# A change to a kernel

A Trainium2 kernel in raw Bass. Each change is traced through the code before it is run; then its result is given, and at the end why.

## The inputs

From the reference program:

~~~python
kernel_name = 'mk_sandwich_d1_jaxref_r8_04eed4'
_drawn_inputs = setup_inputs
def setup_inputs(seed: int=0):
    np.random.seed(seed)
    _w = jnp.asarray
    def _L0_attn_setup():
        import jax, jax.numpy as jnp
        import numpy as np
        D_MODEL = 128
        NUM_HEADS = 16
        D_K = D_MODEL // NUM_HEADS
        B, S = (4, 256)
        key = jax.random.key(seed)
        k1, k2, k3 = jax.random.split(key, 3)
        x = jax.random.normal(k1, (B, S, D_MODEL), dtype=jnp.float32)
        w_qkv = jax.random.normal(k2, (3, NUM_HEADS, D_K, D_MODEL), dtype=jnp.float32) / np.sqrt(D_MODEL)
        w_o = jax.random.normal(k3, (D_MODEL, D_MODEL), dtype=jnp.float32) / np.sqrt(D_MODEL)
        return {'x': x, 'w_qkv': w_qkv, 'w_o': w_o}
    _L0_attn_in = _L0_attn_setup()
    def _L0_ffn_setup():
        import jax, jax.numpy as jnp
        import numpy as np
        D_MODEL = 128
        DEPTH = 8
        M = 2 ** DEPTH
        N_INTERNAL = M - 1
        B, T = (8, 512)
        def _leaf_probs(gate):
            BT = gate.shape[0]
            lp = jnp.ones((BT, M), dtype=gate.dtype)
            for level in range(DEPTH):
                n = 2 ** level
                half = M // (2 * n)
                g = gate[:, n - 1:2 * n - 1]
                f = jnp.stack([1.0 - g, g], axis=-1)
                f = jnp.broadcast_to(f[..., None], (BT, n, 2, half))
                lp = lp * f.reshape(BT, M)
            return lp
        key = jax.random.key(seed)
        ks = jax.random.split(key, 7)
        x = jax.random.normal(ks[0], (B, T, D_MODEL), dtype=jnp.float32)
        Wq = jax.random.normal(ks[1], (D_MODEL, D_MODEL), dtype=jnp.float32) * 0.02
        routers = jax.random.normal(ks[2], (N_INTERNAL, D_MODEL), dtype=jnp.float32) * 0.02
        leaf_keys = jax.random.normal(ks[3], (M, D_MODEL), dtype=jnp.float32) * 0.02
        leaf_values = jax.random.normal(ks[4], (M, D_MODEL), dtype=jnp.float32) * 0.02
        Wout_w = jax.random.normal(ks[5], (D_MODEL, D_MODEL), dtype=jnp.float32) * 0.02
        Wout_b = jax.random.normal(ks[6], (D_MODEL,), dtype=jnp.float32) * 0.02
        return {'x': x, 'Wq': Wq, 'routers': routers, 'leaf_keys': leaf_keys, 'leaf_values': leaf_values, 'Wout_w': Wout_w, 'Wout_b': Wout_b}
    _L0_ffn_in = _L0_ffn_setup()
    _d = {'L0_attn_x': _L0_attn_in['x'], 'L0_attn_w_qkv': _L0_attn_in['w_qkv'], 'L0_attn_w_o': _L0_attn_in['w_o'], 'L0_ffn_Wq': _L0_ffn_in['Wq'], 'L0_ffn_routers': _L0_ffn_in['routers'], 'L0_ffn_leaf_keys': _L0_ffn_in['leaf_keys'], 'L0_ffn_leaf_values': _L0_ffn_in['leaf_values'], 'L0_ffn_Wout_w': _L0_ffn_in['Wout_w'], 'L0_ffn_Wout_b': _L0_ffn_in['Wout_b']}
    _x0 = _d['L0_attn_x']
    _d['L0_attn_x'] = jax.random.normal(jax.random.fold_in(jax.random.key(seed), 1), (32, 256, 128), dtype=_x0.dtype)
    del _x0
    return _d
def setup_inputs(seed=0):
    import zlib
    import numpy as np
    out = dict(_drawn_inputs(seed))
    spreads = {}
    factors = {'L0_ffn_Wq': 8.0,
     'L0_ffn_routers': 8.0,
     'L0_ffn_leaf_values': 7.314,
     'L0_ffn_Wout_w': 7.051}
    for name, (base, spread) in spreads.items():
        noise = np.random.default_rng([zlib.crc32(name.encode()), seed]).standard_normal(out[name].shape)
        drawn = base * np.exp(spread * noise) if base else spread * noise
        out[name] = jnp.asarray(drawn.astype(out[name].dtype))
    for name, factor in factors.items():
        out[name] = (out[name] * factor).astype(out[name].dtype)
    return out
~~~

## The kernel

This version passes the check below. Parts that the changes do not touch are left out, as marked.

~~~python
from contextlib import ExitStack
import numpy as np
import concourse.bass as bass
from concourse import mybir
ALU = mybir.AluOpType
ACT = mybir.ActivationFunctionType
AX_X = mybir.AxisListType.X
F32 = mybir.dt.float32
BF16 = mybir.dt.bfloat16
BATCHES, SEQ, D = 32, 256, 128
HEADS, DK = 16, 8
TILE = 128
PAIRS = HEADS // 2
LEVELS = 8
NODES = 2**LEVELS - 1
GATES = NODES + 1
HALF = 2 ** (LEVELS - 1)
# ... lines 18 to 20 left out
STACK = len(PARTS) * 2 * DK
MROWS = 3
BANK = 512
UNITS = 12
# ... lines 25 to 31 stand in the diff
T_MAX = 27
J_M, T_MROWS = 40, 41
T_EXP = 46
T_CAUSAL0, T_CAUSAL1 = 47, 48
T_PV = 51
# ... lines 37 to 43 stand in the diff
J_LPT, J_RET = 85, 95
T_LN4_STATS, T_LN4_NORM, T_OUT, T_STORE = 96, 98, 99, 100
MISC_JOBS = (J_XT, J_QK, J_V, J_M, J_O[0], J_O[1], J_OT, J_Y, J_X1T, J_Z, J_LPT, J_RET)
LAST = T_STORE // SLOTS
# ... lines 48 to 51 left out
class Batch:
    def __init__(self, turn, at):
# ... lines 54 to 57 left out
        self.two, self.four = at % 2, at % 4
    def has(self, back):
        return self.least >= back
    def count(self, per, plus):
        return self.turn * (TURN * per) + (self.at * per + plus)
    def turns_of(self, ring, per, back=0):
        return self.turn * (TURN // ring * per) + ((self.at - back) // ring + 1) * per
# ... lines 65 to 68 left out
    def batch(self, slot, time):
        if (time - slot) % SLOTS:
            return None
        b = Batch(self.turn, self.at - (time - slot) // SLOTS)
        return b if b.live else None
# ... lines 74 to 81 left out
def sandwich_kernel(nc, x, w_qkv, w_o, Wq, routers, leaf_keys, leaf_values, Wout_w, Wout_b, out):
    x_v = x.rearrange("b (t p) d -> b p t d", p=TILE)
    out_v = out.rearrange("b (t p) d -> b p t d", p=TILE)
    with ExitStack() as ctx:
        def sb(name, shape, dt=F32):
            return ctx.enter_context(nc.sbuf_tensor(name, shape, dt))
        def sem(name):
            return ctx.enter_context(nc.semaphore(name))
        misc = [ctx.enter_context(nc.psum_tensor(f"misc{i}", [128, BANK], F32)) for i in range(2)]
        smax = [ctx.enter_context(nc.psum_tensor(f"smax{i}", [128, BANK], F32)) for i in range(2)]
        sexp = [ctx.enter_context(nc.psum_tensor(f"sexp{i}", [128, BANK], F32)) for i in range(2)]
# ... lines 93 to 98 left out
        eps = sb("eps", [128, 2])
        zero2 = sb("zero2", [128, 2])
        wraw = sb("wraw", [128, 9, 128])
        wT = sb("wT", [128, 9, 128])
        rraw = sb("rraw", [127, 128])
        rT = sb("rT", [128, GATES])
        wqk = sb("wqk", [128, 2, 128])
# ... lines 106 to 112 stand in the diff
        biasb = sb("biasb", [128, 128], BF16)
        xin = [sb(f"xin{i}", [128, 2, 128]) for i in range(2)]
        xn = [sb(f"xn{i}", [128, 2, 128]) for i in range(2)]
        xT = [sb(f"xT{i}", [128, 256]) for i in range(2)]
        parts = [sb(f"parts{i}", [128, 6, 256], BF16) for i in range(2)]
        rest = [sb(f"rest{i}", [128, 2, 256]) for i in range(2)]
        qsec = [sb(f"qsec{i}", [128, 3, 2, 256], BF16) for i in range(2)]
# ... lines 120 to 122 left out
        mx = [sb(f"mx{i}", [128, HEADS, 2]) for i in range(2)]
        mrest = [sb(f"mrest{i}", [32, 128]) for i in range(2)]
        mparts = [sb(f"mparts{i}", [32, 3, 128], BF16) for i in range(2)]
        probs = [sb(f"probs{i}", [128, UNITS, BANK]) for i in range(2)]
        oraw = [sb(f"oraw{i}", [128, 2, BANK]) for i in range(2)]
        rden = [sb(f"rden{i}", [128, 2, HEADS]) for i in range(2)]
        onorm = [sb(f"onorm{i}", [128, 2, HEADS, DK]) for i in range(2)]
        oT = [sb(f"oT{i}", [128, 256]) for i in range(2)]
        y = [sb(f"y{i}", [128, 2, 128]) for i in range(2)]
        yn = [sb(f"yn{i}", [128, 2, 128]) for i in range(2)]
        xres = [sb(f"xres{i}", [128, 2, 128]) for i in range(2)]
        x1 = [sb(f"x1{i}", [128, 2, 128]) for i in range(4)]
        x1n = [sb(f"x1n{i}", [128, 2, 128]) for i in range(2)]
        x1T = [sb(f"x1T{i}", [128, 256]) for i in range(2)]
        u = [sb(f"u{i}", [128, 2, GATES]) for i in range(2)]
        tree = [sb(f"tree{i}", [128, 2, 256]) for i in range(2)]
        right = [sb(f"right{i}", [128, 2, HALF]) for i in range(2)]
        lpT = [sb(f"lpT{i}", [128, 2, 2, 128]) for i in range(2)]
        ret = [sb(f"ret{i}", [128, 2, 128]) for i in range(2)]
        retn = [sb(f"retn{i}", [128, 2, 128]) for i in range(2)]
        outb = [sb(f"outb{i}", [128, 2, 128]) for i in range(2)]
        stats = [[sb(f"stats{k}_{i}", [128, 2, 6]) for i in range(2)] for k in range(4)]
# ... lines 145 to 150 stand in the diff
        bias_loaded = sem("bias_loaded")
        bias_placed = sem("bias_placed")
        zeroed = sem("zeroed")
        const_ready = sem("const_ready")
        vset = sem("vset")
        w_turned = sem("w_turned")
# ... lines 157 to 162 stand in the diff
        x_loaded = [sem(f"x_loaded{i}") for i in range(2)]
        xres_loaded = [sem(f"xres_loaded{i}") for i in range(2)]
        stacked = [sem(f"stacked{i}") for i in range(4)]
        mrows_in = [sem(f"mrows_in{i}") for i in range(2)]
        stored = [sem(f"stored{i}") for i in range(2)]
        stats_done = [sem(f"stats_done{k}") for k in range(4)]
        mv_ready = [sem(f"mv_ready{k}") for k in range(4)]
        rstd_step = [sem(f"rstd_step{k}") for k in range(4)]
        xn_ready = sem("xn_ready")
        xT_ps = sem("xT_ps")
# ... lines 173 to 178 left out
        lo_ready = sem("lo_ready")
        qsec_ready = sem("qsec_ready")
        v_ready = sem("v_ready")
        smax_ps = sem("smax_ps")
        max_done = sem("max_done")
        m_ps = sem("m_ps")
        m_step = sem("m_step")
# ... lines 186 to 191 left out
        rden_ready = sem("rden_ready")
        onorm_ready = sem("onorm_ready")
        oT_ps = sem("oT_ps")
        oT_ready = sem("oT_ready")
        y_ps = sem("y_ps")
        y_ready = sem("y_ready")
        yn_ready = sem("yn_ready")
        x1_ready = sem("x1_ready")
        x1n_ready = sem("x1n_ready")
        x1T_ps = sem("x1T_ps")
        x1T_ready = sem("x1T_ready")
        z_ps = sem("z_ps")
        u_ready = sem("u_ready")
        tree_step = sem("tree_step")
        lpT_ps = sem("lpT_ps")
        lpT_ready = sem("lpT_ready")
        ret_ps = sem("ret_ps")
        ret_ready = sem("ret_ready")
        retn_ready = sem("retn_ready")
        out_ready = sem("out_ready")
        TREE = 2 * (LEVELS - 1) + 1
        w_src = [w_qkv[i].rearrange("h k m -> (h k) m") for i in range(3)] + [
            w_o, Wout_w, Wq, routers[0:128, :], leaf_values[0:128, :], leaf_values[128:256, :]]
        W_Q, W_K, W_V, W_O, W_OUT, W_FQ, W_R0, W_L0, W_L1 = range(9)
        block = ctx.enter_context(nc.Block())
        @block.sync
        def _(sp):
# ... lines 219 to 224 left out
            for st in steps(sp):
                for slot in range(SLOTS):
# ... lines 227 to 232 left out
                    if b:
                        if b.has(4):
                            sp.wait_ge(sexp_ps, b.count(UNITS, -3 * UNITS))
                        for j, (_, part) in enumerate(PARTS):
# ... lines 237 to 242 left out
                            sp.dma_start(kd[b.four][16 * j:16 * j + 16, :, :],
                                         parts[b.two][:, 5 - part, :]).then_inc(stacked[b.four], 16)
                        sp.wait_ge(qsec_ready, b.count(2, 2))
                        for j, (part, _) in enumerate(PARTS):
                            sp.dma_start(qs[b.four][16 * j:16 * j + 16, :, :, :].rearrange("p h s t -> p h (s t)"),
                                         qsec[b.two][:, part, :, :].rearrange("p s t -> p (s t)")
                                         ).then_inc(stacked[b.four], 16)
                    b = st.batch(slot, T_MROWS)
                    if b:
                        sp.wait_ge(m_step, b.count(4, 4))
                        for j in range(MROWS):
                            sp.dma_start(qs[b.four][STACK + j:STACK + j + 1, :, :, :].rearrange("p h s t -> p (h s t)"),
                                         mparts[b.two][:, j, :]).then_inc(mrows_in[b.two], 16)
                    b = st.batch(slot, T_RELOAD)
                    if b:
                        if b.has(2):
# ... lines 259 to 267 left out
        def _(pool):
# ... lines 269 to 273 left out
            nc.gpsimd.memset(eps[:, :], EPS).then_inc(zeroed, 1)
# ... lines 275 to 277 left out
                                    base=0, pattern=[[-1, 128]], channel_multiplier=1).then_inc(const_ready, 1)
            nc.gpsimd.affine_select(out=identb[:, :], in_=identb[:, :], compare_op=ALU.not_equal, fill=1.0,
                                    base=0, pattern=[[-1, 128]], channel_multiplier=1).then_inc(const_ready, 1)
            nc.gpsimd.affine_select(out=mask[:, :], in_=mask[:, :], compare_op=ALU.is_ge, fill=MASKED,
# ... lines 282 to 296 stand in the diff
                    pool.wait_ge(step, b.count(4, 3))
                    nc.gpsimd.tensor_tensor(nmr[k][two][:, :], zero2[:, :], mr[k][two][:, :],
                                            ALU.subtract).then_inc(step, 1)
# ... lines 300 to 303 left out
                                        pattern=[[0, 4], [1, 128]], channel_multiplier=-1
                                        ).then_inc(causal_done, 1)
            for st in steps(pool):
# ... lines 307 to 313 stand in the diff
                        nc.gpsimd.tensor_tensor(parts[b.two][:, 2:4, :], rest[b.two][:, :, :],
                                                parts[b.two][:, 1:5:3, :], ALU.subtract).then_inc(lo_ready, 1)
                    for g in range(4):
# ... lines 317 to 320 left out
                        b = st.batch(slot, T_CAUSAL1 + 3 * g)
                        if b:
                            causal(b, 3 * g + 3, probs[b.two][:, 3 * g + 2, :].rearrange(
# ... lines 324 to 330 stand in the diff
                        pool.wait_ge(xres_loaded[b.two], b.turns_of(2, 16))
                        nc.gpsimd.tensor_tensor(x1[b.four][:, :, :], xres[b.two][:, :, :], yn[b.two][:, :, :],
# ... lines 333 to 342 stand in the diff
                        if b.has(2):
                            pool.wait_ge(stored[b.two], b.turns_of(2, 16, 2))
                        nc.gpsimd.tensor_tensor(outb[b.two][:, :, :], x1[b.four][:, :, :], retn[b.two][:, :, :],
                                                ALU.add).then_inc(out_ready, 1)
        @block.scalar
        def _(act):
            def copy(dst, src):
                return nc.scalar.activation(dst, src, ACT.Copy)
            act.wait_ge(w_turned, 1)
            copy(wT[:, W_V, :], misc[0][:, 256:384]).then_inc(w_copied, 1)
            for j in (W_Q, W_K):
                copy(wqk[:, j, :].rearrange("p (a d h) -> p a d h", a=2, d=DK),
                     misc[0][:, 128 * j:128 * j + 128].rearrange("p (h a d) -> p a d h", a=2, d=DK)
                     ).then_inc(w_copied, 1)
            copy(wT[:, W_O, :], misc[0][:, 384:512]).then_inc(w_copied, 1)
            act.wait_ge(w_turned, 2)
            copy(rT[:, 0:128], misc[1][:, 0:128]).then_inc(w_copied, 1)
            copy(wT[:, W_L0:W_L1 + 1, :].rearrange("p a n -> p (a n)"), misc[1][:, 128:384]).then_inc(w_copied, 1)
            copy(wT[:, W_OUT, :], misc[1][:, 384:512]).then_inc(w_copied, 1)
            act.wait_ge(w_turned, 3)
# ... lines 363 to 375 stand in the diff
                        if b.has(2):
                            act.wait_ge(v_ps, b.count(1, -1))
                        copy(xT[b.two][:, :], misc[slot % 2][:, 0:256]).then_inc(xT_ready, 1)
                    b = st.batch(slot, J_QK)
                    if b:
                        act.wait_ge(qk_ps, b.count(1, 1))
                        if b.has(2):
                            act.wait_ge(stacked[(b.four + 2) % 4], b.turns_of(4, 16 * 12, 2))
                        copy(parts[b.two][:, 0::5, :], misc[slot % 2][:, :].rearrange("p (a n) -> p a n", a=2)
                             ).then_inc(hi_ready, 1)
                    b = st.batch(slot, T_QK_LOW)
                    if b:
                        act.wait_ge(rest_ready, b.count(1, 1))
                        copy(parts[b.two][:, 1:5:3, :], rest[b.two][:, :, :]).then_inc(mid_ready, 1)
                    b = st.batch(slot, J_V)
                    if b:
                        act.wait_ge(v_ps, b.count(1, 1))
                        if b.has(4):
# ... lines 394 to 396 left out
                        copy(vaug[b.four][:, :, :, 0:DK],
                             misc[slot % 2][:, 0:256].rearrange("p (t h d) -> p t h d", t=2, d=DK)
                             ).then_inc(v_ready, 1)
                    for g in (1, 3):
                        b = st.batch(slot, T_PV + 3 * g)
                        if b:
                            act.wait_ge(pv_ps, b.count(4, g + 1))
                            if b.has(2):
# ... lines 405 to 407 left out
                    if b:
                        act.wait_ge(oT_ps, b.count(1, 1))
                        if b.has(2):
                            act.wait_ge(y_ps, b.count(1, -1))
                        copy(oT[b.two][:, :], misc[slot % 2][:, 0:256]).then_inc(oT_ready, 1)
# ... lines 413 to 426 stand in the diff
                        if b.has(2):
                            act.wait_ge(z_ps, b.count(1, -1))
                        copy(x1T[b.two][:, :], misc[slot % 2][:, 0:256]).then_inc(x1T_ready, 1)
                    b = st.batch(slot, J_Z)
                    if b:
                        act.wait_ge(z_ps, b.count(1, 1))
                        if b.has(2):
                            act.wait_ge(tree_step, b.count(TREE, -TREE))
                        nc.scalar.activation(u[b.two][:, :, :].rearrange("p t n -> p (t n)"), misc[slot % 2][:, :],
                                             ACT.Tanh, scale=0.5).then_inc(u_ready, 1)
                    b = st.batch(slot, J_LPT)
                    if b:
                        act.wait_ge(lpT_ps, b.count(1, 1))
                        if b.has(2):
                            act.wait_ge(ret_ps, b.count(1, -1))
                        copy(lpT[b.two][:, :, :, :].rearrange("p t a n -> p (t a n)"), misc[slot % 2][:, :]
                             ).then_inc(lpT_ready, 1)
# ... lines 444 to 457 stand in the diff
                            act.wait_ge(sexp_ps, b.count(UNITS, n + 1))
                            if b.has(2):
                                act.wait_ge(pv_ps, b.count(4, -8 + n // 3 + 1))
                            nc.scalar.activation(probs[b.two][:, n, :], sexp[n % 2][:, :], ACT.Exp,
                                                 scale=float(DK) ** -0.5).then_inc(exp_done, 1)
        @block.vector
        def _(dve):
# ... lines 465 to 467 left out
            for i in range(2):
                nc.vector.memset(qsec[i][:, :, :, :], 0.0).then_inc(vset, 1)
            nc.vector.memset(biasb[:, :], 0.0).then_inc(vset, 1)
            nc.vector.memset(wg[:, NODES:GATES], 0.0).then_inc(vset, 1)
            dve.wait_ge(vset, 12)
# ... lines 473 to 516 stand in the diff
                        if b.has(2):
                            dve.wait_ge(lo_ready, b.count(1, -1))
# ... lines 519 to 600 stand in the diff
                            g, kind = n // 3, n % 3
# ... lines 602 to 616 stand in the diff
                return nc.tensor.matmul(dst, lhsT, rhs, start=start, stop=stop, skip_group_check=True)
            pe.wait_ge(const_ready, 6)
            pe.wait_ge(w_loaded, 160)
            for j in range(4):
                last = nc.tensor.transpose(misc[0][:, 128 * j:128 * j + 128], wraw[:, j, :], ident[:, :])
            last.then_inc(w_turned, 1)
            for j, w in enumerate((W_R0, W_L0, W_L1, W_OUT)):
                last = nc.tensor.transpose(misc[1][:, 128 * j:128 * j + 128], wraw[:, w, :], ident[:, :])
            last.then_inc(w_turned, 1)
            nc.tensor.transpose(smax[0][:, 0:127], rraw[:, :], ident[0:127, 0:127]).then_inc(w_turned, 1)
            pe.wait_ge(w_copied, 8)
            mm(smax[1][:, 0:NODES], wraw[:, W_FQ, :], rT[:, 0:NODES], True, True).then_inc(w_fused, 1)
            leaves = wT[:, W_L0:W_L1 + 1, :].rearrange("p a n -> p (a n)")
            mm(sexp[0][:, 0:128], leaves[:, 0::2], wT[:, W_OUT, :], True, True)
            mm(sexp[0][:, 128:256], leaves[:, 1::2], wT[:, W_OUT, :], True, True).then_inc(w_fused, 1)
# ... lines 632 to 634 left out
            def causal_mask(dst, heads):
                mm(dst, identb[:, :], mask[:, :].unsqueeze(1).broadcast_to([128, heads, 128]), True, False)
            misc_read = {J_XT: (xT_ready, 1, 1), J_QK: (rest_ready, 1, 1), J_V: (v_ready, 1, 1), J_M: (m_step, 4, 2),
                         J_O[0]: (onorm_ready, 2, 1), J_O[1]: (onorm_ready, 2, 2), J_OT: (oT_ready, 1, 1),
                         J_Y: (y_ready, 1, 1), J_X1T: (x1T_ready, 1, 1), J_Z: (u_ready, 1, 1),
                         J_LPT: (lpT_ready, 1, 1), J_RET: (ret_ready, 1, 1)}
            for st in steps(pe):
                for slot in range(SLOTS):
                    bank = misc[slot % 2]
# ... lines 644 to 652 left out
                    if b:
                        pe.wait_ge(xn_ready, b.count(2, 2))
                        for t in range(2):
                            last = nc.tensor.transpose(bank[:, 128 * t:128 * t + 128], xn[b.two][:, t, :], ident[:, :])
                        last.then_inc(xT_ps, 1)
                    b = st.batch(slot, J_QK)
                    if b:
                        pe.wait_ge(xT_ready, b.count(1, 1))
                        for j in range(2):
                            last = mm(bank[:, 256 * j:256 * j + 256], wqk[:, j, :], xT[b.two][:, :], True, True)
                        last.then_inc(qk_ps, 1)
                    b = st.batch(slot, J_V)
                    if b:
                        for t in range(2):
                            last = mm(bank[:, 128 * t:128 * t + 128], xT[b.two][:, 128 * t:128 * t + 128],
                                      wT[:, W_V, :], True, True)
                        last.then_inc(v_ps, 1)
                    b = st.batch(slot, J_M)
                    if b:
                        pe.wait_ge(max_done, b.count(UNITS, UNITS))
                        nc.tensor.transpose(bank[0:32, 0:128], mx[b.two][:, :, :].rearrange("p h t -> p (h t)"),
                                            ident[:, :]).then_inc(m_ps, 1)
                    for x in range(2):
                        b = st.batch(slot, J_O[x])
                        if b:
                            pe.wait_ge(oraw_ready, b.count(2, x + 1))
                            for t in range(2):
                                for g in range(2):
                                    last = nc.tensor.transpose(bank[:, 256 * t + 128 * g:256 * t + 128 * g + 128],
                                                               oraw[b.two][:, x, 256 * g + 128 * t:256 * g + 128 * t + 128],
                                                               ident[:, :])
                            last.then_inc(o_ps, 1)
                    b = st.batch(slot, J_OT)
                    if b:
                        pe.wait_ge(onorm_ready, b.count(2, 2))
                        for t in range(2):
                            last = nc.tensor.transpose(bank[:, 128 * t:128 * t + 128],
                                                       onorm[b.two][:, t, :, :].rearrange("p h d -> p (h d)"), ident[:, :])
                        last.then_inc(oT_ps, 1)
                    b = st.batch(slot, J_Y)
                    if b:
# ... lines 694 to 700 stand in the diff
                        pe.wait_ge(x1n_ready, b.count(2, 2))
                        for t in range(2):
                            last = nc.tensor.transpose(bank[:, 128 * t:128 * t + 128], x1n[b.two][:, t, :], ident[:, :])
                        last.then_inc(x1T_ps, 1)
                    b = st.batch(slot, J_Z)
                    if b:
                        pe.wait_ge(x1T_ready, b.count(1, 1))
                        for t in range(2):
                            last = mm(bank[:, GATES * t:GATES * t + GATES], x1T[b.two][:, 128 * t:128 * t + 128],
                                      wg[:, :], True, True)
                        last.then_inc(z_ps, 1)
                    b = st.batch(slot, J_LPT)
                    if b:
                        pe.wait_ge(tree_step, b.count(TREE, TREE))
                        for t in range(2):
                            nc.tensor.transpose(bank[:, 256 * t:256 * t + 128], tree[b.two][:, t, HALF:2 * HALF], ident[:, :])
                            last = nc.tensor.transpose(bank[:, 256 * t + 128:256 * t + 256], right[b.two][:, t, :], ident[:, :])
                        last.then_inc(lpT_ps, 1)
                    b = st.batch(slot, J_RET)
                    if b:
                        pe.wait_ge(lpT_ready, b.count(1, 1))
                        mm(bank[:, 0:256], onesb[:, :], biasb[:, :].unsqueeze(1).broadcast_to([128, 2, 128]), True, False)
                        for t in range(2):
                            mm(bank[:, 128 * t:128 * t + 128], lpT[b.two][:, t, 0, :], lva[:, :], False, False)
                            last = mm(bank[:, 128 * t:128 * t + 128], lpT[b.two][:, t, 1, :], lvb[:, :], False, True)
                        last.then_inc(ret_ps, 1)
                    for n in range(UNITS):
                        b = st.batch(slot, T_EXP + n)
                        if b:
                            g, kind = n // 3, n % 3
                            if n == 0:
                                pe.wait_ge(mrows_in[b.two], b.turns_of(2, 48))
                            if n >= 2 or b.has(1):
                                pe.wait_ge(exp_done, b.count(UNITS, n - 1))
                            S, Q, K = sexp[n % 2], qs[b.four], kd[b.four]
                            if kind < 2:
                                hp = 2 * g + kind
                                last = mm(S[:, :], K[0:STACK + MROWS, hp, 0:128],
# ... lines 739 to 745 left out
                    for n in range(UNITS):
                        b = st.batch(slot, T_MAX + n)
                        if b:
# ... lines 749 to 753 left out
                            S, Q, K = smax[n % 2], qs[b.four], kd[b.four]
# ... lines 755 to 767 left out
                    for g in range(4):
                        b = st.batch(slot, T_PV + 3 * g)
                        if b:
# ... lines 771 to 776 left out
                            O = pvps[g // 2]
# ... lines 778 to 805 left out
~~~

## The check

Each version is built for the chip and then run in the instruction-level simulator with its race detector on. The run must end, and the outputs must be finite and agree with the reference within bounds. A version can fail by a data race, a semaphore race, a deadlock, NaN or inf, wrong values, a read of memory that it has not written, or a refusal by the build. The simulator fills memory that was never written with NaN and refuses most reads of bytes that still belong to an earlier tile.

## Change 1, to the kernel above

~~~diff
--- before.py
+++ after.py
@@ -25,7 +25,7 @@
 SLOTS = 12
 TURN = 4
 T_LOAD = 0
-T_LN1_STATS, T_LN1_NORM = 6, 8
+T_LN1_STATS, T_LN1_NORM = 7, 10
 J_XT = 12
 J_QK, T_QK_REST, T_QK_LOW, T_STACK = 14, 15, 16, 18
 J_V = 15
@@ -37,7 +37,7 @@
 T_RELOAD = 60
 J_O = (58, 65)
 J_OT, J_Y = 67, 69
-T_LN2_STATS, T_LN2_NORM, T_X1 = 70, 72, 73
+T_LN2_STATS, T_LN2_NORM, T_X1 = 70, 71, 72
 T_LN3_STATS, T_LN3_NORM = 74, 76
 J_X1T, J_Z = 78, 80
 T_TREE = 81
@@ -106,7 +106,11 @@
         wg = sb("wg", [128, GATES])
         lva = sb("lva", [128, 128])
         lvb = sb("lvb", [128, 128])
-        lvd = sb("lvd", [128, 128])
+        lvd = sb("lvd", [128, 3, 128])
+        woc = sb("woc", [128, 128])
+        cstats = sb("cstats", [128, 4, 6])
+        cmean = sb("cmean", [128, 4, 2])
+        bias_c = sb("bias_c", [1, 128])
         bias0 = sb("bias0", [1, 128])
         bias_r = sb("bias_r", [1, 2, 128])
         bias_p = sb("bias_p", [1, 3, 128], BF16)
@@ -145,6 +149,8 @@
         mv = [[sb(f"mv{k}_{i}", [128, 2, 2]) for i in range(2)] for k in range(4)]
         vare = [[sb(f"vare{k}_{i}", [128, 2]) for i in range(2)] for k in range(4)]
         rstd = [[sb(f"rstd{k}_{i}", [128, 2]) for i in range(2)] for k in range(4)]
+        msq = [[sb(f"msq{k}_{i}", [128, 2]) for i in range(2)] for k in range(4)]
+        square = sb("square", [128, 2, 128])
         mr = [[sb(f"mr{k}_{i}", [128, 2]) for i in range(2)] for k in range(4)]
         nmr = [[sb(f"nmr{k}_{i}", [128, 2]) for i in range(2)] for k in range(4)]
         w_loaded = sem("w_loaded")
@@ -157,6 +163,7 @@
         w_copied = sem("w_copied")
         w_fused = sem("w_fused")
         lv_step = sem("lv_step")
+        centre_step = sem("centre_step")
         w_ready = sem("w_ready")
         bias_step = sem("bias_step")
         buffers_set = sem("buffers_set")
@@ -282,15 +289,17 @@
                                     base=0, pattern=[[-1, 128]], channel_multiplier=1).then_inc(const_ready, 1)
             nc.gpsimd.affine_select(out=onesb[:, :], in_=onesb[:, :], compare_op=ALU.is_ge, fill=1.0,
                                     base=-3, pattern=[[0, 128]], channel_multiplier=1).then_inc(const_ready, 1)
-            def rstd_of(k, b, steps_each):
+            def rstd_of(k, b):
+                two, step = b.two, rstd_step[k]
+                steps_each = 4 if k == 0 else 2
                 pool.wait_ge(mv_ready[k], b.count(2, 2))
-                two, step = b.two, rstd_step[k]
-                nc.gpsimd.tensor_tensor(vare[k][two][:, :], mv[k][two][:, :, 1], eps[:, :],
+                variance = msq[k][two][:, :] if k in (1, 3) else mv[k][two][:, :, 1]
+                nc.gpsimd.tensor_tensor(vare[k][two][:, :], variance, eps[:, :],
                                         ALU.add).then_inc(step, 1)
                 pool.wait_ge(step, b.count(steps_each, 1))
                 nc.gpsimd.tensor_tensor(rstd[k][two][:, :], vare[k][two][:, :], neghalf[:, :],
                                         ALU.pow).then_inc(step, 1)
-                if steps_each == 4:
+                if k == 0:
                     pool.wait_ge(step, b.count(4, 2))
                     nc.gpsimd.tensor_tensor(mr[k][two][:, :], mv[k][two][:, :, 0], rstd[k][two][:, :],
                                             ALU.mult).then_inc(step, 1)
@@ -307,7 +316,7 @@
                 for slot in range(SLOTS):
                     b = st.batch(slot, T_LN1_STATS)
                     if b:
-                        rstd_of(0, b, 2)
+                        rstd_of(0, b)
                     b = st.batch(slot, T_QK_LOW)
                     if b:
                         pool.wait_ge(mid_ready, b.count(1, 1))
@@ -324,7 +333,7 @@
                                 "p (h s) -> p h s", h=4))
                     b = st.batch(slot, T_LN2_STATS)
                     if b:
-                        rstd_of(1, b, 4)
+                        rstd_of(1, b)
                     b = st.batch(slot, T_X1)
                     if b:
                         pool.wait_ge(yn_ready, b.count(2, 2))
@@ -333,10 +342,10 @@
                                                 ALU.add).then_inc(x1_ready, 1)
                     b = st.batch(slot, T_LN3_STATS)
                     if b:
-                        rstd_of(2, b, 2)
+                        rstd_of(2, b)
                     b = st.batch(slot, T_LN4_STATS)
                     if b:
-                        rstd_of(3, b, 4)
+                        rstd_of(3, b)
                     b = st.batch(slot, T_OUT)
                     if b:
                         pool.wait_ge(retn_ready, b.count(2, 2))
@@ -363,13 +372,26 @@
             copy(rT[:, 128:NODES], smax[0][:, 0:127]).then_inc(w_copied, 1)
             act.wait_ge(w_fused, 1)
             copy(wg[:, 0:NODES], smax[1][:, 0:NODES]).then_inc(w_ready, 1)
-            def normalise(k, b, dst, src):
+            def mean_squares(k, b, src):
                 for t in range(2):
-                    nc.scalar.activation(dst[b.two][:, t, :], src[b.two][:, t, :], ACT.Identity,
-                                         bias=nmr[k][b.two][:, t:t + 1], scale=rstd[k][b.two][:, t:t + 1]
-                                         ).then_inc(yn_ready if k == 1 else retn_ready, 1)
+                    nc.scalar.activation(square[:, t, :], src[:, 128 * t:128 * t + 128], ACT.Square,
+                                         scale=float(D) ** -0.5, accum_out=msq[k][b.two][:, t:t + 1]
+                                         ).then_inc(mv_ready[k], 1)
+            def scale_rows(k, b, dst, src, ready):
+                for t in range(2):
+                    nc.scalar.activation(dst[:, t, :], src[:, t, :], ACT.Copy, scale=rstd[k][b.two][:, t:t + 1]
+                                         ).then_inc(ready, 1)
             for st in steps(act):
                 for slot in range(SLOTS):
+                    b = st.batch(slot, T_LN1_NORM)
+                    if b:
+                        act.wait_ge(rstd_step[0], b.count(4, 4))
+                        if b.has(2):
+                            act.wait_ge(xT_ps, b.count(1, -1))
+                        for t in range(2):
+                            nc.scalar.activation(xn[b.two][:, t, :], xin[b.two][:, t, :], ACT.Identity,
+                                                 bias=nmr[0][b.two][:, t:t + 1], scale=rstd[0][b.two][:, t:t + 1]
+                                                 ).then_inc(xn_ready, 1)
                     b = st.batch(slot, J_XT)
                     if b:
                         act.wait_ge(xT_ps, b.count(1, 1))
@@ -413,14 +435,15 @@
                     b = st.batch(slot, J_Y)
                     if b:
                         act.wait_ge(y_ps, b.count(1, 1))
+                        mean_squares(1, b, misc[slot % 2])
                         copy(y[b.two][:, :, :].rearrange("p t n -> p (t n)"), misc[slot % 2][:, 0:256]
                              ).then_inc(y_ready, 1)
                     b = st.batch(slot, T_LN2_NORM)
                     if b:
-                        act.wait_ge(rstd_step[1], b.count(4, 4))
+                        act.wait_ge(rstd_step[1], b.count(2, 2))
                         if b.has(2):
                             act.wait_ge(x1_ready, b.count(1, -1))
-                        normalise(1, b, yn, y)
+                        scale_rows(1, b, yn[b.two], y[b.two], yn_ready)
                     b = st.batch(slot, J_X1T)
                     if b:
                         act.wait_ge(x1T_ps, b.count(1, 1))
@@ -444,14 +467,15 @@
                     b = st.batch(slot, J_RET)
                     if b:
                         act.wait_ge(ret_ps, b.count(1, 1))
+                        mean_squares(3, b, misc[slot % 2])
                         copy(ret[b.two][:, :, :].rearrange("p t n -> p (t n)"), misc[slot % 2][:, 0:256]
                              ).then_inc(ret_ready, 1)
                     b = st.batch(slot, T_LN4_NORM)
                     if b:
-                        act.wait_ge(rstd_step[3], b.count(4, 4))
+                        act.wait_ge(rstd_step[3], b.count(2, 2))
                         if b.has(2):
                             act.wait_ge(out_ready, b.count(1, -1))
-                        normalise(3, b, retn, ret)
+                        scale_rows(3, b, retn[b.two], ret[b.two], retn_ready)
                     for n in range(UNITS):
                         b = st.batch(slot, T_EXP + n)
                         if b:
@@ -473,44 +497,68 @@
             for i in range(4):
                 last = nc.vector.memset(vaug[i][:, :, :, DK:DK + 1], 1.0)
             last.then_inc(buffers_set, 1)
+            centred = [0]
+            def centre(dst, src, rows):
+                n = centred[0]
+                centred[0] += 1
+                nc.vector.bn_stats(cstats[0:rows, n, :], src).then_inc(centre_step, 1)
+                dve.wait_ge(centre_step, 3 * n + 1)
+                nc.vector.bn_aggr(cmean[0:rows, n, :], cstats[0:rows, n, :]).then_inc(centre_step, 1)
+                dve.wait_ge(centre_step, 3 * n + 2)
+                nc.vector.tensor_scalar(dst, src, cmean[0:rows, n, 0:1], None, ALU.subtract).then_inc(centre_step, 1)
+                dve.wait_ge(centre_step, 3 * n + 3)
             dve.wait_ge(bias_loaded, 16)
+            centre(bias_c[:, :], bias0[:, :], 1)
             for j in range(3):
-                src = bias0[:, :] if j == 0 else bias_r[:, j - 1, :]
+                src = bias_c[:, :] if j == 0 else bias_r[:, j - 1, :]
                 nc.vector.tensor_copy(bias_p[:, j, :], src).then_inc(bias_step, 1)
                 if j < 2:
                     dve.wait_ge(bias_step, 2 * j + 1)
                     nc.vector.tensor_tensor(bias_r[:, j, :], src, bias_p[:, j, :], ALU.subtract).then_inc(bias_step, 1)
                     dve.wait_ge(bias_step, 2 * j + 2)
+            dve.wait_ge(w_copied, 4)
+            centre(woc[:, :], wT[:, W_O, :], 128)
             dve.wait_ge(w_fused, 2)
-            nc.vector.tensor_scalar(lva[:, :], sexp[0][:, 0:128], 0.5 ** (LEVELS - 1), None, ALU.mult).then_inc(lv_step, 1)
-            nc.vector.tensor_scalar(lvd[:, :], sexp[0][:, 128:256], 0.5 ** LEVELS, None, ALU.mult).then_inc(lv_step, 1)
+            nc.vector.tensor_scalar(lvd[:, 0, :], sexp[0][:, 0:128], 0.5 ** (LEVELS - 1), None, ALU.mult).then_inc(lv_step, 1)
+            nc.vector.tensor_scalar(lvd[:, 1, :], sexp[0][:, 128:256], 0.5 ** LEVELS, None, ALU.mult).then_inc(lv_step, 1)
             dve.wait_ge(lv_step, 2)
-            nc.vector.scalar_tensor_tensor(out=lvb[:, :], in0=lva[:, :], scalar=-0.5, in1=lvd[:, :],
+            centre(lva[:, :], lvd[:, 0, :], 128)
+            centre(lvd[:, 2, :], lvd[:, 1, :], 128)
+            nc.vector.scalar_tensor_tensor(out=lvb[:, :], in0=lva[:, :], scalar=-0.5, in1=lvd[:, 2, :],
                                            op0=ALU.mult, op1=ALU.add).then_inc(w_ready, 1)
             def stats_of(k, b, src):
-                two = b.two
                 for t in range(2):
-                    nc.vector.bn_stats(stats[k][two][:, t, :], src[:, t, :]).then_inc(stats_done[k], 1)
+                    nc.vector.bn_stats(stats[k][b.two][:, t, :], src[:, t, :]).then_inc(stats_done[k], 1)
+            def aggregate(k, b):
                 for t in range(2):
                     dve.wait_ge(stats_done[k], b.count(2, t + 1))
                     dve.nop(nofuse=True)
-                    nc.vector.bn_aggr(mv[k][two][:, t, :], stats[k][two][:, t, :]).then_inc(mv_ready[k], 1)
-            def normalise(k, b, dst, src, ready):
-                for t in range(2):
-                    nc.vector.tensor_scalar(dst[:, t, :], src[:, t, :], mv[k][b.two][:, t, 0:1],
-                                            rstd[k][b.two][:, t:t + 1], ALU.subtract, ALU.mult).then_inc(ready, 1)
+                    nc.vector.bn_aggr(mv[k][b.two][:, t, :], stats[k][b.two][:, t, :]).then_inc(mv_ready[k], 1)
+            def tree_level(b, k):
+                U, L, n = u[b.two], tree[b.two], 2**k
+                if k == 0:
+                    dve.wait_ge(u_ready, b.count(1, 1))
+                    if b.has(2):
+                        dve.wait_ge(lpT_ps, b.count(1, -1))
+                    nc.vector.tensor_scalar(L[:, :, 2:3], U[:, :, 0:1], -1.0, 1.0, ALU.mult, ALU.add
+                                            ).then_inc(tree_step, 1)
+                    nc.vector.tensor_scalar(L[:, :, 3:4], U[:, :, 0:1], 1.0, None, ALU.add).then_inc(tree_step, 1)
+                    return
+                dve.wait_ge(tree_step, b.count(TREE, 2 * k))
+                if k < LEVELS - 1:
+                    nc.vector.scalar_tensor_tensor(
+                        out=L[:, :, 2 * n:4 * n:2], in0=U[:, :, n - 1:2 * n - 1], scalar=1.0,
+                        in1=L[:, :, n:2 * n], op0=ALU.subtract, op1=ALU.mult, reverse0=True).then_inc(tree_step, 1)
+                dst = L[:, :, 2 * n + 1:4 * n:2] if k < LEVELS - 1 else right[b.two][:, :, :]
+                nc.vector.scalar_tensor_tensor(
+                    out=dst, in0=U[:, :, n - 1:2 * n - 1], scalar=1.0,
+                    in1=L[:, :, n:2 * n], op0=ALU.add, op1=ALU.mult).then_inc(tree_step, 1)
             for st in steps(dve):
                 for slot in range(SLOTS):
                     b = st.batch(slot, T_LN1_STATS)
                     if b:
                         dve.wait_ge(x_loaded[b.two], b.turns_of(2, 16))
                         stats_of(0, b, xin[b.two])
-                    b = st.batch(slot, T_LN1_NORM)
-                    if b:
-                        dve.wait_ge(rstd_step[0], b.count(2, 2))
-                        if b.has(2):
-                            dve.wait_ge(xT_ps, b.count(1, -1))
-                        normalise(0, b, xn[b.two], xin[b.two], xn_ready)
                     b = st.batch(slot, T_QK_REST)
                     if b:
                         dve.wait_ge(hi_ready, b.count(1, 1))
@@ -519,82 +567,31 @@
                         nc.vector.tensor_tensor(rest[b.two][:, :, :],
                                                 misc[J_QK % 2][:, :].rearrange("p (a n) -> p a n", a=2),
                                                 parts[b.two][:, 0::5, :], ALU.subtract).then_inc(rest_ready, 1)
-                    b = st.batch(slot, T_STACK)
-                    if b:
-                        dve.wait_ge(lo_ready, b.count(1, 1))
-                        for ab in range(2):
-                            rows = slice(64 * ab, 64 * ab + 64)
-                            nc.vector.tensor_copy(qsec[b.two][rows, :, ab, :], parts[b.two][rows, 0:3, :]
-                                                  ).then_inc(qsec_ready, 1)
                     b = st.batch(slot, J_M)
                     if b:
-                        two, src = b.two, misc[slot % 2][0:32, 0:128]
                         dve.wait_ge(m_ps, b.count(1, 1))
                         if b.has(2):
-                            dve.wait_ge(mrows_in[two], b.turns_of(2, 48, 2))
-                        nc.vector.tensor_copy(mparts[two][:, 0, :], src).then_inc(m_step, 1)
-                        dve.wait_ge(m_step, b.count(4, 1))
-                        nc.vector.tensor_tensor(mrest[two][:, :], src, mparts[two][:, 0, :], ALU.subtract
-                                                ).then_inc(m_step, 1)
+                            dve.wait_ge(mrows_in[b.two], b.turns_of(2, 48, 2))
+                        nc.vector.tensor_copy(mparts[b.two][:, 0, :], misc[J_M % 2][0:32, 0:128]).then_inc(m_step, 1)
+                    b = st.batch(slot, J_M + 1)
+                    if b:
                         dve.wait_ge(m_step, b.count(4, 2))
-                        nc.vector.tensor_copy(mparts[two][:, 1, :], mrest[two][:, :]).then_inc(m_step, 1)
-                        dve.wait_ge(m_step, b.count(4, 3))
-                        nc.vector.tensor_tensor(mparts[two][:, 2, :], mrest[two][:, :], mparts[two][:, 1, :],
-                                                ALU.subtract).then_inc(m_step, 1)
+                        nc.vector.tensor_copy(mparts[b.two][:, 1, :], mrest[b.two][:, :]).then_inc(m_step, 1)
                     for x in range(2):
                         b = st.batch(slot, J_O[x])
                         if b:
-                            o = misc[slot % 2][:, :].rearrange("p (t h c) -> p t h c", t=2, h=8)
-                            den = rden[b.two][:, :, 8 * x:8 * x + 8]
                             dve.wait_ge(o_ps, b.count(2, x + 1))
-                            nc.vector.reciprocal(den, o[:, :, :, DK]).then_inc(rden_ready, 1)
-                            dve.wait_ge(rden_ready, b.count(2, x + 1))
-                            if b.has(2):
-                                dve.wait_ge(oT_ps, b.count(1, -1))
-                            nc.vector.tensor_tensor(onorm[b.two][:, :, 8 * x:8 * x + 8, :], o[:, :, :, 0:DK],
-                                                    den.unsqueeze(3).broadcast_to([128, 2, 8, DK]), ALU.mult
-                                                    ).then_inc(onorm_ready, 1)
-                    b = st.batch(slot, T_LN2_STATS)
-                    if b:
-                        dve.wait_ge(y_ready, b.count(1, 1))
-                        stats_of(1, b, y[b.two])
+                            nc.vector.reciprocal(rden[b.two][:, :, 8 * x:8 * x + 8],
+                                                 misc[slot % 2][:, :].rearrange("p (t h c) -> p t h c", t=2, h=8)[:, :, :, DK]
+                                                 ).then_inc(rden_ready, 1)
                     b = st.batch(slot, T_LN3_STATS)
                     if b:
                         dve.wait_ge(x1_ready, b.count(1, 1))
                         stats_of(2, b, x1[b.four])
-                    b = st.batch(slot, T_LN3_NORM)
-                    if b:
-                        dve.wait_ge(rstd_step[2], b.count(2, 2))
-                        if b.has(2):
-                            dve.wait_ge(x1T_ps, b.count(1, -1))
-                        normalise(2, b, x1n[b.two], x1[b.four], x1n_ready)
-                    b = st.batch(slot, T_TREE)
-                    if b:
-                        U, L = u[b.two], tree[b.two]
-                        dve.wait_ge(u_ready, b.count(1, 1))
-                        if b.has(2):
-                            dve.wait_ge(lpT_ps, b.count(1, -1))
-                        nc.vector.tensor_scalar(L[:, :, 2:3], U[:, :, 0:1], -1.0, 1.0, ALU.mult, ALU.add
-                                                ).then_inc(tree_step, 1)
-                        nc.vector.tensor_scalar(L[:, :, 3:4], U[:, :, 0:1], 1.0, None, ALU.add).then_inc(tree_step, 1)
-                        for k in range(1, LEVELS - 1):
-                            n = 2**k
-                            dve.wait_ge(tree_step, b.count(TREE, 2 * k))
-                            nc.vector.scalar_tensor_tensor(
-                                out=L[:, :, 2 * n:4 * n:2], in0=U[:, :, n - 1:2 * n - 1], scalar=1.0,
-                                in1=L[:, :, n:2 * n], op0=ALU.subtract, op1=ALU.mult, reverse0=True
-                            ).then_inc(tree_step, 1)
-                            nc.vector.scalar_tensor_tensor(
-                                out=L[:, :, 2 * n + 1:4 * n:2], in0=U[:, :, n - 1:2 * n - 1], scalar=1.0,
-                                in1=L[:, :, n:2 * n], op0=ALU.add, op1=ALU.mult).then_inc(tree_step, 1)
-                        dve.wait_ge(tree_step, b.count(TREE, TREE - 1))
-                        nc.vector.scalar_tensor_tensor(
-                            out=right[b.two][:, :, :], in0=U[:, :, HALF - 1:NODES], scalar=1.0,
-                            in1=L[:, :, HALF:2 * HALF], op0=ALU.add, op1=ALU.mult).then_inc(tree_step, 1)
-                    b = st.batch(slot, T_LN4_STATS)
-                    if b:
-                        dve.wait_ge(ret_ready, b.count(1, 1))
-                        stats_of(3, b, ret[b.two])
+                    for k in range(0, LEVELS, 2):
+                        b = st.batch(slot, T_TREE + k // 2)
+                        if b:
+                            tree_level(b, k)
                     for n in range(UNITS):
                         b = st.batch(slot, T_MAX + n)
                         if b:
@@ -602,15 +599,56 @@
                             if b.has(2):
                                 dve.wait_ge(m_ps, b.count(1, -1))
                             dve.wait_ge(smax_ps, b.count(UNITS, n + 1))
-                            if kind == 0:
-                                nc.vector.tensor_reduce(mx[b.two][:, 4 * g:4 * g + 4, 0],
-                                                        smax[n % 2][:, :].rearrange("p (h t) -> p h t", h=4),
-                                                        AX_X, ALU.max).then_inc(max_done, 1)
-                            else:
-                                h = 4 * g + 2 * (kind - 1)
-                                nc.vector.tensor_reduce(mx[b.two][:, h:h + 2, 1],
-                                                        smax[n % 2][:, :].rearrange("p (h t) -> p h t", h=2),
-                                                        AX_X, ALU.max).then_inc(max_done, 1)
+                            heads = 4 if kind == 0 else 2
+                            h = 4 * g if kind == 0 else 4 * g + 2 * (kind - 1)
+                            nc.vector.tensor_reduce(mx[b.two][:, h:h + heads, min(kind, 1)],
+                                                    smax[n % 2][:, :].rearrange("p (h t) -> p h t", h=heads),
+                                                    AX_X, ALU.max).then_inc(max_done, 1)
+                    b = st.batch(slot, T_LN1_STATS)
+                    if b:
+                        aggregate(0, b)
+                    b = st.batch(slot, J_M)
+                    if b:
+                        dve.wait_ge(m_step, b.count(4, 1))
+                        nc.vector.tensor_tensor(mrest[b.two][:, :], misc[J_M % 2][0:32, 0:128], mparts[b.two][:, 0, :],
+                                                ALU.subtract).then_inc(m_step, 1)
+                    b = st.batch(slot, J_M + 1)
+                    if b:
+                        dve.wait_ge(m_step, b.count(4, 3))
+                        nc.vector.tensor_tensor(mparts[b.two][:, 2, :], mrest[b.two][:, :], mparts[b.two][:, 1, :],
+                                                ALU.subtract).then_inc(m_step, 1)
+                    for x in range(2):
+                        b = st.batch(slot, J_O[x])
+                        if b:
+                            dve.wait_ge(rden_ready, b.count(2, x + 1))
+                            if b.has(2):
+                                dve.wait_ge(oT_ps, b.count(1, -1))
+                            nc.vector.tensor_tensor(onorm[b.two][:, :, 8 * x:8 * x + 8, :],
+                                                    misc[slot % 2][:, :].rearrange("p (t h c) -> p t h c", t=2, h=8)[:, :, :, 0:DK],
+                                                    rden[b.two][:, :, 8 * x:8 * x + 8].unsqueeze(3).broadcast_to([128, 2, 8, DK]),
+                                                    ALU.mult).then_inc(onorm_ready, 1)
+                    b = st.batch(slot, T_LN3_STATS)
+                    if b:
+                        aggregate(2, b)
+                    b = st.batch(slot, T_LN3_NORM)
+                    if b:
+                        dve.wait_ge(rstd_step[2], b.count(2, 2))
+                        if b.has(2):
+                            dve.wait_ge(x1T_ps, b.count(1, -1))
+                        for t in range(2):
+                            nc.vector.tensor_scalar(x1n[b.two][:, t, :], x1[b.four][:, t, :], mv[2][b.two][:, t, 0:1],
+                                                    rstd[2][b.two][:, t:t + 1], ALU.subtract, ALU.mult).then_inc(x1n_ready, 1)
+                    for k in range(1, LEVELS, 2):
+                        b = st.batch(slot, T_TREE + k // 2)
+                        if b:
+                            tree_level(b, k)
+                    b = st.batch(slot, T_STACK)
+                    if b:
+                        dve.wait_ge(lo_ready, b.count(1, 1))
+                        for ab in range(2):
+                            rows = slice(64 * ab, 64 * ab + 64)
+                            nc.vector.tensor_copy(qsec[b.two][rows, :, ab, :].bitcast(F32),
+                                                  parts[b.two][rows, 0:3, :].bitcast(F32)).then_inc(qsec_ready, 1)
         @block.tensor
         def _(pe):
             def mm(dst, lhsT, rhs, start, stop):
@@ -694,7 +732,7 @@
                         pe.wait_ge(oT_ready, b.count(1, 1))
                         for t in range(2):
                             last = mm(bank[:, 128 * t:128 * t + 128], oT[b.two][:, 128 * t:128 * t + 128],
-                                      wT[:, W_O, :], True, True)
+                                      woc[:, :], True, True)
                         last.then_inc(y_ps, 1)
                     b = st.batch(slot, J_X1T)
                     if b:
~~~

### Trace

1. The hunks in order.
 - Times: LN1 stats/norm become 7/10 and LN2 norm/X1 become 71/72.
 - Buffers: `lvd` grows to three planes; `woc`, `cstats`, `cmean`, `bias_c`, `msq`, `square` and semaphore `centre_step` are new.
 - Pool `rstd_of`: four steps for k=0, two otherwise; k=1,3 take `msq` as the variance.
 - ACT: LN1 normalise moves here; `mean_squares` reads `misc` before the `y` and `ret` copies; `scale_rows` replaces `normalise`.
 - DVE setup: `centre` runs on the bias, W_O and both leaf tables.
 - DVE loop: stats split from aggregation; J_M, J_O and the tree split around the max reductions; STACK goes last with an F32 bitcast. DVE stats for k=1 and k=3 are removed, along with their `y_ready` and `ret_ready` waits.
 - PE: J_Y uses `woc`.

2. `centre` counts. Calls run n=0 (bias), 1 (W_O), 2 (lva), 3 (lvd plane 2), filling the four planes of `cstats` and `cmean`. Each call makes three increments and waits 3n+1, 3n+2, 3n+3, so the last value is 12. `wT[:, W_O, :]` is the fourth ACT copy (V, Q, K, O), matched by `dve.wait_ge(w_copied, 4)`. `bias_c` is read after wait 3, and `lva` after wait 9. `woc` is finished before DVE makes its final `w_ready` increment.

3. Values. `ret` is a combination of `lva` rows, `lvb` rows and the bias, and `lvb = -0.5*lva + lvd[2]`. All are centred along the 128 output features, so the row mean of `ret` is zero; likewise `y` through `woc`. `Square` with scale 128^-0.5 sums to the mean square, which is then the variance. The algebra holds up to rounding.

4. LN1 on ACT. Pool makes vare, rstd, mr, nmr: increments 1 to 4, waited as `b.count(4, 4)`. DVE aggregates at the end of slot 7, pool follows, ACT normalises in slot 10, PE transposes at time 12 behind `xn_ready` 2. `xn` reuse waits `xT_ps`. The load's own wait at lines 227-232 is left out. `xn_ready` still counts two per batch, with ACT as its only source.

5. Does any semaphore get two sources? `mv_ready[0]` and `[2]` come from DVE, `[1]` and `[3]` from ACT, each two per batch. `rstd_step[1]` and `[3]` step by two, and the ACT waits were changed to `b.count(2, 2)`. No mixing is visible in `mv_ready` or `rstd_step`.

6. J_M: increment 1 early in slot 4, increment 2 at the slot's end; 3 and 4 in slot 5, waiting 2 and 3. PE frees the bank on `(m_step, 4, 2)`, after both PSUM reads. SP waits 4 at time 41. The maxima between them need only `smax_ps`, and PE next uses misc[0] in slot 6, so no cycle shows.

7. Tree: k=0 and 1 at time 81, 2 and 3 at 82, 4 and 5 at 83, 6 and 7 at 84. Increments are 2 + 12 + 1 = 15 = TREE. Level 7 waits 14 and then writes `right`. PE waits 15 at time 85. Counts agree.

8. J_O: the reciprocal comes before the maxima and the multiply after, with `rden_ready` x+1 between. STACK still waits `lo_ready`; 256 bf16 become 128 F32 words on each side, with shapes equal.

9. `square` has one copy. Can two ACT writes to it lie unordered? k=1 writes at slot 9 and k=3 at slot 11. Each write increments `mv_ready[k]`, pool waits for both, and ACT waits `rstd_step[1]` at time 71 (slot 11), placed before J_RET in the same slot. From k=3 back to k=1, the `rstd_step[3]` wait at slot 2 serves. Ordered.

10. `msq`, `rstd` reuse: pool's T_X1 waits `yn_ready` and T_OUT waits `retn_ready`, so ACT's reads of `rstd` two batches back are over. ACT's rewrite of `msq` follows its own earlier wait on `rstd_step`. Closed.

11. The removed waits. Formerly DVE's `dve.wait_ge(y_ready, ...)` put the copy into `y` ahead of the statistics, hence ahead of `rstd_step[1]` and ACT's read. Now ACT issues `mean_squares(1, ...)`, which increments `mv_ready[1]`, and only afterwards the copy into `y` with `y_ready`. Pool may start from the first two instructions alone. At 71 ACT waits `rstd_step[1]` and `scale_rows` reads `y`. Nothing in that chain includes the copy, and ACT has no wait on `y_ready`.

12. Could another chain cover it? In a middle trip, slot 9 also holds exp unit n=11 (57 = 48 + 9) of the next batch, issued after the `y` copy. Pool's slot-9 causal work at T_CAUSAL1 + 9 = 57 precedes `rstd_of(1)` at slot 10, but its wait lines are left out. A cover by that path needs the next batch.

13. Last batch, at = 31: J_Y falls in step 36, slot 9; the exp unit there would belong to batch 32, which is not live. PE's bank wait on `y_ready` comes in slot 11 before RET, and returns to ACT as `ret_ps` at J_RET, which ACT issues after LN2_NORM. No printed wait orders copy before read.

14. `ret` is the same. Copy at 95 follows `mean_squares(3, ...)`; `scale_rows` at 98 waits only `rstd_step[3]`. In middle trips PE's LPT at slot 1 may wait `ret_ready` for bank misc[1], and ACT then waits `lpT_ps`. For batch 31 that LPT, at time 97, would be batch 32's and is absent. The read of `ret` is unordered by any semaphore.

15. Does ScalarE's own queue close it? The Trainium skill gives ScalarE a strict FIFO, yet its Vector page says a same-engine read-after-write is unsafe without a semaphore, and reports a ScalarE accumulator result read stale by the next op. FIFO issue is not completion. The kernel's own same-engine RAW waits (`stats_done`, `tree_step`, `rden_ready`) follow that rule. In practice the pool round trip outlasts the copy, so values would likely be right; a detector that demands ordering would still object.

16. Weighing. Counts, algebra and slot order close. The one open place is ACT's read of its own `y` and `ret`, certain to lack a semaphore in the drain. The forecast is a data race there, with a pass remaining if the detector accepts ScalarE's queue order.

Verdict before the run: it fails with a data race (chance of passing: 42 in 100).

### Result

The version failed with a data race.

~~~text
RaceCondition: Single-core race (core 0)
READ(y1) without proper synchronization with prior op WRITE(y1) which is Activation instruction #1076, but this READ is only synchronized with Activation instructions through #1075.
Prior Instruction I-2476 : ACT Activation out=[dt.float32@y1_set:[[256, 128], [1, 256]]] in=[dt.float32@misc1_set:[[512, 128], [1, 256]], 0, 1, 0] func=ActivationFunctionType.Copy  update:S[y_ready]++1
Current Instruction I-2479 : ACT Activation wait:S[x1_ready]>=30 out=[dt.float32@yn1_set:[[256, 128], [1, 128]]] in=[dt.float32@y1_set:[[256, 128], [1, 128]], 0, dt.float32@rstd1_1_set:[[2, 128], [1, 1]], 0] func=ActivationFunctionType.Copy  update:S[yn_ready]++1
~~~

## Trying a fix

Steps 11 and 13 found it. Prior write I-2476 (#1076) is batch 31's copy into y1, incrementing `y_ready`; reader I-2479 is its `scale_rows`, whose x1_ready>=30 is `b.count(1, -1)`. Coverage ends at #1075. Step 14 gives `ret` the same gap, so both reads need the copy's semaphore.

~~~diff
--- before.py
+++ after.py
@@ -444,4 +444,5 @@
                         if b.has(2):
                             act.wait_ge(x1_ready, b.count(1, -1))
+                        act.wait_ge(y_ready, b.count(1, 1))
                         scale_rows(1, b, yn[b.two], y[b.two], yn_ready)
                     b = st.batch(slot, J_X1T)
@@ -476,4 +477,5 @@
                         if b.has(2):
                             act.wait_ge(out_ready, b.count(1, -1))
+                        act.wait_ge(ret_ready, b.count(1, 1))
                         scale_rows(3, b, retn[b.two], ret[b.two], retn_ready)
                     for n in range(UNITS):
~~~

Each copy increments its semaphore once per batch, so `b.count(1, 1)` is exactly this batch's copy. Both copies stand earlier in ScalarE's own program, at 69 before 71 and 95 before 98, so no deadlock arises and no space is used. The race first showed in batch 31, which suggests that middle trips are ordered. What remains is a fault later in the drain or a value error that the race hid; a pass is likely. Chance of passing: 88 in 100.

The patched version passed the check.

The pass confirms that the two waits close the race, and that the F32 bitcast and the rest of the drain stay within the check; the patched version was not run on a chip. It cures the fault and keeps the whole change. It gives up only that ScalarE may start either scaling before its copy has ended. Waits on `y_ready` and `ret_ready` in Pool's `rstd_of` would likely order it too. The `ret` hunk was not tested alone.

## Why change 1 failed

The deciding rule is the check's: ScalarE's queue order does not by itself order its own write before its own read. A wait, made by the reader or reaching it through another engine, must cover the increment of that write or of a ScalarE compute instruction after it, or an explicit drain must stand between the two. Here the chain through Pool covered only #1075, the instruction before the copy. The Trainium skill agrees for a same-engine read-after-write.

Before the change, DVE waited `y_ready` and `ret_ready` before its statistics, so `rstd_step` followed each copy. The skill's measured cases are adjacent instructions, whereas a Pool round trip intervenes here, so harm on a chip is unclear.

The trace in hindsight. Two steps leave out a wait, without effect on the outcome. Step 6 says the maxima "need only `smax_ps`", but from the third batch on they also wait `m_ps` at `b.count(1, -1)`. Step 14 says `scale_rows` "waits only `rstd_step[3]`", but the code also waits `out_ready` at `b.count(1, -1)`. Both waits reach only to the batch two back, so neither orders the copy.

Steps 11 and 13 decided it, and both hold: 31 + 69 // 12 = 36, slot 9. Recounts hold too: `TREE` = 2 + 12 + 1 = 15, `centre_step` ends at 12, and misc[0] is next used in slot 6.

The result settles the doubt about the detector in steps 15 and 16. Step 14's `ret` gap never raised a message of its own; the patched version adds a wait for it, not tested alone. Step 8 tested only the shapes of the F32 bitcast; the patched version keeps the bitcast and its values pass in the simulator. Steps 4 and 12 rest partly on left-out lines, and step 15's "values would likely be right" is a guess.

To carry over. When statistics move from the stored copy to its PSUM source, check that the later reader of the copy is still ordered after the copy, by the copy's own semaphore or by a chain that includes the copy, and test the last batch, where work of following batches no longer supplies an order by chance.
